# A change to a kernel

A Trainium2 kernel in raw Bass. Each change is traced through the code before it is run; then its result is given, and at the end why.

## The inputs

From the reference program:

~~~python
kernel_name = 'mk_gnn_preln_d2_gnn_r32_82bd08'
~~~

The reference program's inputs, by name, type and shape:

~~~text
x: float32 [50000, 128]
src: int32 [50000]
dst: int32 [50000]
edge_attr_64: float32 [50000, 64]
edge_weight: float32 [50000]
node_vec: float32 [50000]
L0_gnn_W0: float32 [128, 128]
L0_gnn_b0: float32 [128]
L0_gnn_W1: float32 [128, 128]
L0_gnn_b1: float32 [128]
L0_gnn_W2: float32 [128, 128]
L0_gnn_b2: float32 [128]
L0_gnn_g0: float32 [128]
L0_gnn_be0: float32 [128]
L0_gnn_g1: float32 [128]
L0_gnn_be1: float32 [128]
L1_gnn_Wt: float32 [1, 64]
L1_gnn_bt: float32 [64]
L1_gnn_Wq1: float32 [128, 128]
L1_gnn_bq1: float32 [128]
L1_gnn_Wk1: float32 [128, 128]
L1_gnn_bk1: float32 [128]
L1_gnn_Wv1: float32 [128, 128]
L1_gnn_bv1: float32 [128]
L1_gnn_We1: float32 [128, 128]
L1_gnn_Wskip1: float32 [128, 128]
L1_gnn_bskip1: float32 [128]
L1_gnn_Wq2: float32 [128, 128]
L1_gnn_bq2: float32 [128]
L1_gnn_Wk2: float32 [128, 128]
L1_gnn_bk2: float32 [128]
L1_gnn_Wv2: float32 [128, 128]
L1_gnn_bv2: float32 [128]
L1_gnn_We2: float32 [128, 128]
L1_gnn_Wskip2: float32 [128, 128]
L1_gnn_bskip2: float32 [128]
~~~

## The kernel

This version passes the check below. Parts that the changes do not touch are left out, as marked.

~~~python
import math
from contextlib import ExitStack
import concourse.bass as bass
from concourse import mybir
F32 = mybir.dt.float32
BF16 = mybir.dt.bfloat16
I32 = mybir.dt.int32
U32 = mybir.dt.uint32
ALU = mybir.AluOpType
ACT = mybir.ActivationFunctionType
AX = mybir.AxisListType
P = 128
NJ = 8
EG = 7
# ... lines 15 to 18 left out
W0COLS = 132
BIG = 1.0e38
ZPARTS = 14
# ... lines 22 to 25 left out
class Steps:
# ... lines 27 to 30 left out
    def mark(self, ins):
        ins.then_inc(self.sem, 1)
        self.k += 1
# ... lines 34 to 39 left out
def fresh_semaphores(nc, st, names, primed=None, gpsimd_dma=()):
    assert len(names) <= len(st.pool)
    nc.gpsimd.sem_clear(range(st.pool[0].num, st.pool[-1].num + 1))
    sems = dict(zip(names, st.pool))
    for name, credit in (primed or {}).items():
        nc.gpsimd.sem_inc(sems[name], credit)
    nc.all_engine_barrier()
    for name in gpsimd_dma:
        sems[name] = st.ctx.enter_context(nc.semaphore(f"{name}_{st.phase}"))
    return sems
def setup_phase(nc, st, a):
    N, E, EC, NR = st.N, st.E, st.EC, st.NR
    full = E // EC
    rest = E - full * EC
    s = fresh_semaphores(nc, st, ["fill", "load", "load2", "zero", "step", "diag", "bc", "diag2", "tri", "msgpad"])
    with ExitStack() as ctx:
        sb = lambda n, sh, d=F32: ctx.enter_context(nc.sbuf_tensor(n, sh, d))
        dst_i = sb("dst_i", [P, EC], I32)
        zeros = st.zeros
        next_i = sb("next_i", [P, 1], I32)
        nextf = sb("nextf", [P, 1])
        lastf = sb("lastf", [P, EC])
        tmp = sb("tmp", [P, EC])
# ... lines 63 to 66 left out
        block = ctx.enter_context(nc.Block())
        n_w = 0
        @block.gpsimd
        def _(pool):
            nc.gpsimd.memset(zeros[:, :], 0.0).then_inc(s["fill"], 1)
# ... lines 72 to 87 left out
        def _(sp):
            nonlocal n_w
            plain = [(st.w[0], a["L0_gnn_W0"]), (st.w[1], a["L0_gnn_W1"]), (st.w[2], a["L0_gnn_W2"])]
            for c in range(2):
                for j, name in enumerate(("Wk", "Wv", "Wq", "Wskip")):
                    plain.append((st.w4[:, c, j * P:(j + 1) * P], a[f"L1_gnn_{name}{c + 1}"]))
                    bias = a[f"L1_gnn_b{name[1:]}{c + 1}"]
                    plain.append((st.b4[:, c, j * P:(j + 1) * P],
                                  bias.rearrange("(o n) -> o n", o=1).broadcast_to([P, P])))
                plain.append((st.we[:, c * P:(c + 1) * P], a[f"L1_gnn_We{c + 1}"]))
            for layer in range(3):
                plain.append((st.b0[:, layer, :],
                              a[f"L0_gnn_b{layer}"].rearrange("(o n) -> o n", o=1).broadcast_to([P, P])))
            for j, name in enumerate(("g0", "be0", "g1", "be1")):
                plain.append((st.gb[:, j:j + 1], a[f"L0_gnn_{name}"].rearrange("(n o) -> n o", o=1)))
            TD = st.TD
            plain.append((st.wt[:, :], a["L1_gnn_Wt"].broadcast_to([P, TD])))
            plain.append((st.bt[:, :], a["L1_gnn_bt"].rearrange("(o n) -> o n", o=1).broadcast_to([P, TD])))
            for dst, src in plain:
                sp.dma_start(dst if isinstance(dst, bass.AP) else dst[:, :], src).then_inc(s["load"], 16)
            n_w = st.n_plain = len(plain)
            sp.wait_ge(s["fill"], 11)
            edge_lists = [(st.src_i, a["src"]), (dst_i, a["dst"]), (st.ew, a["edge_weight"])]
            for tile, flat in edge_lists:
                sp.dma_start(tile[0:full, :],
                             flat[0:full * EC].rearrange("(p t) -> p t", t=EC)).then_inc(s["load2"], 16)
                sp.dma_start(tile[full:full + 1, 0:rest],
                             flat[full * EC:E].rearrange("(o t) -> o t", o=1)).then_inc(s["load2"], 16)
            with nc.allow_non_contiguous_dma(reason="one element per partition"):
                sp.dma_start(next_i[0:full, :],
                             a["dst"][EC:EC + (full - 1) * EC + 1:EC].rearrange("(p o) -> p o", o=1)
                             ).then_inc(s["load2"], 16)
            G, tail = st.NGROUPS - 1, st.TAILP
            nvv = st.nv[:, :].rearrange("p (g j) -> p g j", j=NJ)
            sp.dma_start(nvv[:, 0:G, :],
                         a["node_vec"][0:G * P * NJ].rearrange("(g p j) -> p g j", p=P, j=NJ)
                         ).then_inc(s["load2"], 16)
            sp.dma_start(nvv[0:tail, G, :],
                         a["node_vec"][G * P * NJ:N].rearrange("(p j) -> p j", j=NJ)).then_inc(s["load2"], 16)
            sp.wait_ge(s["load"], 16 * n_w)
            sp.wait_ge(s["load2"], 16 * 9)
        @block.scalar
        def _(act):
            act.dma_start(st.msg[0:E, :].rearrange("(p r) d -> p (r d)", p=16),
                          a["edge_attr_64"].rearrange("(p r) d -> p (r d)", p=16),
                          max_dma_last_dim=32768).then_inc(st.filled, 16)
            act.wait_ge(s["fill"], 11)
# ... lines 135 to 148 stand in the diff
            chain.start(0)
            def link(ins):
                chain.mark(ins)
                chain.wait(dve)
            dve.wait_ge(s["load2"], 16 * 9)
            dve.wait_ge(s["load"], 16 * st.n_plain)
            link(nc.vector.tensor_copy(st.dstf[:, :], dst_i[:, :]))
            link(nc.vector.tensor_copy(nextf[:, :], next_i[:, :]))
            link(nc.vector.memset(st.cont[:, 0:1], 0.0))
            link(nc.vector.tensor_tensor(st.cont[:, 1:EC], st.dstf[:, 1:EC], st.dstf[:, 0:EC - 1], ALU.is_equal))
            link(nc.vector.memset(st.contn[:, EC - 1:EC], 0.0))
            link(nc.vector.tensor_scalar(st.contn[:, 0:EC - 1], st.cont[:, 1:EC], 1.0, None, ALU.mult))
            link(nc.vector.tensor_tensor(lastf[:, 0:EC - 1], st.dstf[:, 0:EC - 1], st.dstf[:, 1:EC], ALU.not_equal))
            link(nc.vector.tensor_tensor(lastf[:, EC - 1:EC], st.dstf[:, EC - 1:EC], nextf[:, :], ALU.not_equal))
            link(nc.vector.tensor_scalar(tmp[:, :], lastf[:, :], -float(NO_NODE), float(NO_NODE),
                                         ALU.mult, ALU.add))
            link(nc.vector.tensor_tensor(tmp[:, :], tmp[:, :], st.dstf[:, :], ALU.add))
            link(nc.vector.tensor_copy(st.sidx_i[:, :], tmp[:, :]))
            link(nc.vector.tensor_scalar(tmp[:, :], st.dstf[:, :], float(N - 1), None, ALU.min))
            link(nc.vector.tensor_copy(st.qidx_i[:, :], tmp[:, :]))
            link(nc.vector.tensor_scalar(st.pen[:, :], st.cont[:, :], BIG, -BIG, ALU.mult, ALU.add))
            link(nc.vector.tensor_scalar(st.penn[:, :], st.contn[:, :], BIG, -BIG, ALU.mult, ALU.add))
            first, last = st.dstf[:, 0:1], st.dstf[:, EC - 1:EC]
            link(nc.vector.tensor_scalar(st.in_first[:, :], st.dstf[:, :], first, None, ALU.is_equal))
            link(nc.vector.tensor_scalar(st.in_last[:, :], st.dstf[:, :], last, None, ALU.is_equal))
            link(nc.vector.tensor_tensor(ends[:, 0:1], first, last, ALU.not_equal))
            link(nc.vector.tensor_scalar(st.two_ended[:, :], ends[:, 0:1], 1.0, None, ALU.mult))
            link(nc.vector.tensor_tensor(ends[:, 1:2], ends[:, 0:1], lastf[:, EC - 1:EC], ALU.max))
            link(nc.vector.tensor_scalar(ends[:, 2:3], ends[:, 1:2], -float(NO_NODE), float(NO_NODE),
                                         ALU.mult, ALU.add))
            link(nc.vector.tensor_tensor(ends[:, 3:4], ends[:, 2:3], first, ALU.add))
            link(nc.vector.tensor_copy(st.carry_to[:, :], ends[:, 3:4]))
            link(nc.vector.tensor_copy(st.carry_from[:, :], first))
            dve.wait_ge(s["tri"], 2)
            link(nc.vector.tensor_scalar(diag[:, 0, :], st.ident[:, :], first, None, ALU.mult))
            chain.mark(nc.vector.tensor_scalar(diag[:, 1, :], st.ident[:, :], last, None, ALU.mult))
            dve.sem_inc(s["diag2"], 1)
            chain.wait(dve)
            nc.vector.memset(ends[:, 0:1], 0.0).then_inc(s["diag"], 1)
            dve.wait_ge(s["bc"], 1)
            for m, (row, col) in enumerate(((0, first), (1, first), (0, last), (1, last))):
                link(nc.vector.tensor_scalar(st.same[:, m, :], st.psA[:, 0, row * P:(row + 1) * P], col, None,
                                             ALU.is_equal))
            link(nc.vector.tensor_tensor(st.carry[:, :], st.same[:, 2, :], st.tri[:, :], ALU.mult))
            k3 = slice(0, 3)
            part = lambda m: bits[k3, m, :]
            b4 = st.b4[k3, :, :].rearrange("p c n -> p (c n)")
            link(nc.vector.tensor_copy(part(0), b4))
            link(nc.vector.tensor_tensor(left[k3, :], b4, part(0), ALU.subtract))
            link(nc.vector.tensor_copy(part(1), left[k3, :]))
            link(nc.vector.tensor_tensor(left[k3, :], left[k3, :], part(1), ALU.subtract))
            link(nc.vector.tensor_copy(part(2), left[k3, :]))
            b3 = st.bias3[k3, :, :].rearrange("p c n -> p (c n)")
            link(nc.vector.tensor_scalar(b3, part(0), st.ident[k3, 0:1], None, ALU.mult))
            for m in (1, 2):
                link(nc.vector.scalar_tensor_tensor(b3, part(m), st.ident[k3, m:m + 1], b3, ALU.mult, ALU.add))
            link(nc.vector.memset(st.ones3[:, :], 1.0))
            link(nc.vector.tensor_scalar(st.pen_same[:, :, :], st.same[:, :, :], BIG, -BIG, ALU.mult, ALU.add))
        @block.tensor
        def _(pe):
            pe.wait_ge(s["diag"], 1)
            nc.tensor.matmul(st.psA[:, 0, 0:P], st.ones[:, :], diag[:, 0, :], start=True, stop=True)
            nc.tensor.matmul(st.psA[:, 0, P:2 * P], st.ones[:, :], diag[:, 1, :],
                             start=True, stop=True).then_inc(s["bc"], 1)
def pipelined(eng, groups, stages, hi=None):
    deepest = max(lag for _, lag in stages)
    lo = -(-deepest // 2)
    hi = groups // 2 if hi is None else hi
    def step(k):
        for body, lag in stages:
            if 0 <= k - lag < groups:
                body(k - lag, (k - lag) % 2, (k - lag) // 2)
    for k in range(2 * lo):
        step(k)
    with eng.Fori(lo, hi) as pair:
        for c in range(2):
            for body, lag in stages:
                d = (c - lag) // 2
                body(2 * pair + (c - lag), (c - lag) % 2, pair + d if d else pair)
    for k in range(2 * hi, groups + deepest):
        step(k)
def node_phase(nc, st, kind, agg=None, add=None, resid=None, bias=None, w=None, wide=None, affine=None,
               stores=(), final=None, first_table=False):
# ... lines 232 to 249 stand in the diff
    ycols = W0COLS if kind == "deg" else P
    grouped = lambda t: t.rearrange("(g p j) d -> p g j d", p=P, j=NJ)
    with ExitStack() as ctx:
        sb = lambda n, sh, d=F32: ctx.enter_context(nc.sbuf_tensor(f"{n}_{st.phase}", sh, d))
        A = sb("A", [P, 2, NJ, acols]) if agg is not None else None
        Y = sb("Y", [P, 2, NJ, ycols]) if add is not None else None
        X = sb("X", [P, 2, NJ, P]) if resid is not None else None
        Z = sb("Z", [P, 2, NJ, P])
        S = sb("S", [P, 2, NJ, P]) if sage else Z
        nrm = sb("nrm", [P, 2, NJ, P]) if norm else Z
        bn = sb("bn", [P, 2, NJ, 6])
# ... lines 261 to 291 stand in the diff
                sp.wait_ge(s["z_out"], g + 1)
                if final.shape[0] == N and isinstance(g, int) and g == G:
                    sp.dma_start(final[G * P * NJ:N, :].rearrange("(p j) d -> p j d", j=NJ),
                                 Z[0:st.TAILP, slot, :, :]).then_inc(z_stored[slot], 16)
                else:
                    dst = grouped(final[0:G * P * NJ, :]) if final.shape[0] == N else grouped(final)
                    sp.dma_start(dst[:, bass.ds(g, 1), :, :].rearrange("p g j d -> p g (j d)"),
                                 Z[:, slot:slot + 1, :, :].rearrange("p g j d -> p g (j d)")
                                 ).then_inc(z_stored[slot], 16)
            def z_retire(g, slot, i):
                sp.wait_ge(z_stored[slot], 16 * (i + 1))
                sp.sem_inc(s["z_free"], 1)
# ... lines 304 to 311 stand in the diff
                    sp.wait_ge(s["y_out_odd"], (g + 1) * (units // 2) + 2)
                else:
                    sp.wait_ge(s["y_out"], (g + 1) * units + 4)
                if first_table:
                    sp.wait_ge(s["nv_put"], g + 1)
                for table, lo, hi in stores:
                    sp.dma_start(grouped(table)[:, bass.ds(g, 1), :, :].rearrange("p g j d -> p (g j) d"),
                                 O[:, slot, :, lo:hi]).then_inc(stored[slot], 16)
# ... lines 320 to 334 stand in the diff
                pool.wait_ge(loaded[slot], 16 * nload * (i + 1))
                if sage:
                    pool.wait_ge(s["taken"], g + 1)
                elif kind == "conv":
                    pool.wait_ge(s["tposed"], g * NJ + NJ)
                elif kind == "first":
                    pool.wait_ge(s["normed"], g * NJ + NJ)
                else:
                    pool.wait_ge(s["z_free"], g + 1)
                if kind == "first":
# ... lines 345 to 351 stand in the diff
                    pool.sem_inc(s["fence"], 1)
                    ins = nc.gpsimd.tensor_tensor(
                        S[:, slot, :, :], S[:, slot, :, :],
                        st.inv[:, bass.ds(g * NJ, NJ)].unsqueeze(2).broadcast_to([P, NJ, P]), ALU.mult)
                ins.then_inc(s["z_ready"], 1)
            pipelined(pool, G + 1, [(body, 0)])
        @block.vector
        def _(dve):
            if first_table:
                for slot in range(2):
                    nc.vector.memset(O[:, slot, :, P + 1:W0COLS], 1.0).then_inc(s["ones"], 1)
                dve.wait_ge(s["ones"], 2)
            chain = Steps(s["step"], (4 if kind == "deg" else 0)
                          + (2 * NJ - 1 if norm else 0))
            chain_b = Steps(s["step_b"], 1)
            bcast = lambda ap: ap.unsqueeze(2).broadcast_to([P, NJ, P])
# ... lines 368 to 378 stand in the diff
                    chain.mark(nc.vector.tensor_scalar(st.inv[:, bass.ds(g * NJ, NJ)], inv[:, slot, :], 1.0, None,
                                                       ALU.mult))
                    chain.wait(dve)
                if sage:
                    dve.wait_ge(s["normed"], g * NJ + NJ)
                    if final is not None:
                        dve.wait_ge(s["z_free"], g + 1)
                    shift = st.b0[:, bias, :].unsqueeze(1).broadcast_to([P, NJ, P])
                    if kind == "deg":
                        nc.vector.tensor_tensor(z, S[:, slot, :, :], bcast(st.inv[:, bass.ds(g * NJ, NJ)]),
                                                ALU.mult).then_inc(s["taken"], 1)
                        dve.wait_ge(s["taken"], g + 3)
                        chain.mark(nc.vector.tensor_tensor(z, z, shift, ALU.add))
                        chain.wait(dve)
                    else:
# ... lines 394 to 400 stand in the diff
                    for j in range(NJ):
                        chain.mark(nc.vector.bn_stats(bn[:, slot, j, :], Z[:, slot, j, :]))
                    chain.wait(dve)
                    dve.sem_inc(s["fence"], 1)
                    for j in range(NJ):
                        ins = nc.vector.bn_aggr(mv[:, slot, j, :], bn[:, slot, j, :])
                        if j < NJ - 1:
                            chain.mark(ins)
                    ins.then_inc(s["stats"], 1)
                    chain.wait(dve)
                chain.end()
            def normalise(g, slot, i):
                chain_b.start(g)
                dve.wait_ge(s["std"], g + 1)
                chain_b.mark(nc.vector.reciprocal(rstd[:, slot, :], std[:, slot, :]))
                chain_b.wait(dve)
                dve.wait_ge(s["tposed"], g * NJ + NJ)
                for j in range(NJ):
                    nc.vector.tensor_scalar(nrm[:, slot, j, :], Z[:, slot, j, :], mv[:, slot, j, 0:1],
                                            rstd[:, slot, j:j + 1], ALU.subtract,
                                            ALU.mult).then_inc(s["normed"], 1)
            def products_out(g, slot, i):
                dve.wait_ge(s["o_free"], g + 1)
                for u in range(0, units, 2):
                    dve.wait_ge(s["y_done"], g * units + u + 1 + 2 * units)
                    nc.vector.tensor_tensor(O[:, slot, u, :], psB[:, u % 4, :], st.b4[:, wide, :],
                                            ALU.add).then_inc(s["y_out"], 1)
            def node_vec_out(g, slot, i):
                dve.wait_ge(s["o_free"], g + 1)
                nc.vector.tensor_scalar(O[:, slot, :, P], st.nv[:, bass.ds(g * NJ, NJ)], 1.0, None,
                                        ALU.mult).then_inc(s["nv_put"], 1)
            stages = [(statistics, 0)] if norm or kind == "final" else []
            if norm:
                stages.insert(0 if kind == "first" else 1, (normalise, 1))
            if first_table:
                stages.append((node_vec_out, 2))
            if wide_n:
                stages.append((products_out, 2 if norm else 0))
            pipelined(dve, G + 1, stages)
        if kind == "final":
            return
        @block.scalar
        def _(act):
            def deviation(g, slot, i):
                act.wait_ge(s["stats"], g + 1)
                act.activation(std[:, slot, :], mv[:, slot, :, 1], ACT.Sqrt,
                               bias=st.eps[:, 0:1]).then_inc(s["std"], 1)
            def features(g, slot, i):
                for half in range(2):
                    act.wait_ge(s["tposed"], g * NJ + (half + 1) * HALF + 2 * NJ)
                    act.wait_ge(s["y_done"], g * units + units)
                    out = hT[:, slot, half * BANK:(half + 1) * BANK]
                    src = psA[:, 2 * slot + half, :]
                    if kind == "conv":
                        ins = act.activation(out, src, ACT.Copy)
                    elif affine is None:
                        ins = act.activation(out, src, ACT.Relu)
                    else:
                        ins = act.activation(out, src, ACT.Relu, scale=st.gb[:, affine:affine + 1],
                                             bias=st.gb[:, affine + 1:affine + 2])
                    ins.then_inc(s["h_ready"], 1)
            def products_out(g, slot, i):
                act.wait_ge(s["o_free"], g + 1)
                for u in range(units):
                    act.wait_ge(s["y_done"], g * units + u + 1 + 2 * units)
                    act.activation(O[:, slot, HALF * u:HALF * (u + 1), 0:P],
                                   psB[:, 2 * slot + u, :].rearrange("p (j d) -> p j d", d=P),
                                   ACT.Copy).then_inc(s["y_out"], 1)
            def odd_products_out(g, slot, i):
                act.wait_ge(s["o_free"], g + 1)
# ... lines 471 to 476 stand in the diff
        @block.tensor
        def _(pe):
            def transposes(g, slot, i):
                if norm:
                    pe.wait_ge(s["normed"], g * NJ + NJ + 2 * NJ)
                else:
                    pe.wait_ge(s["z_ready"], g + 3)
                pe.wait_ge(s["h_ready"], g * 2 + 2)
                for j in range(NJ):
                    nc.tensor.transpose(psA[:, 2 * slot + j // HALF, (j % HALF) * P:(j % HALF + 1) * P],
                                        nrm[:, slot, j, :], st.ident[:, :]).then_inc(s["tposed"], 1)
            def products(g, slot, i):
                for u in range(units):
                    if u % (units // 2) == 0:
                        pe.wait_ge(s["h_ready"], g * 2 + u // (units // 2) + 1 + 4)
                    if wide_n:
                        pe.wait_ge(s["y_out_odd" if u % 2 else "y_out"], g * (units // 2) + u // 2 + 1)
                    else:
                        pe.wait_ge(s["y_out"], g * units + u + 1)
                    if wide_n:
                        odd = u % 2 == 1
                        ins = nc.tensor.matmul(psB[:, u % 4, :], hT[:, slot, u * P:(u + 1) * P],
                                               st.w4[:, wide, :], start=True, stop=not odd)
                        if odd:
                            ins = nc.tensor.matmul(psB[:, u % 4, :], st.ones3[:, :], st.bias3[:, wide, :],
                                                   start=False, stop=True)
                    else:
                        for j in range(HALF):
                            t = u * HALF + j
                            ins = nc.tensor.matmul(psB[:, 2 * slot + u, j * P:(j + 1) * P],
                                                   hT[:, slot, t * P:(t + 1) * P], st.w[w][:, :],
                                                   start=True, stop=True)
                    ins.then_inc(s["y_done"], 1)
            pipelined(pe, G + 1, [(transposes, 0), (products, 1)])
def edge_groups(eng, total, body):
    with eng.Fori(0, total // 2) as i:
        for slot in range(2):
            body(2 * i + slot, slot, i)
def segment_sum_phase(nc, st, table, cols, agg, embed=False, take_rel=False, weighted=None):
    EC, NG = st.EC, st.EC // EG
    TD, MD = st.TD, st.MD
    names = ["idx_copied", "sidx_copied", "fence", "summed", "rel", "start",
             "msg0", "msg1", "step", "ang", "tenc", "tposed", "eat", "e_done", "e_out", "e_st0", "e_st1",
             "v0", "v1", "weighted", "tail",
             "sums_free", "eb_free"]
    primed = dict(summed=2 * EG, sums_free=2, rel=2, weighted=2, tenc=2, ang=2, tposed=2 * EG,
# ... lines 523 to 526 left out
    with ExitStack() as ctx:
        sb = lambda n, sh, d=F32: ctx.enter_context(nc.sbuf_tensor(f"{n}_{st.phase}", sh, d))
# ... lines 529 to 540 left out
        block = ctx.enter_context(nc.Block())
        @block.gpsimd
        def _(pool):
            def gathers(g, slot):
# ... lines 545 to 547 left out
                pool.sem_inc(s["fence"], 1)
# ... lines 549 to 551 left out
                pool.sem_inc(s["fence"], 1)
                for j in range(EG):
                    nc.gpsimd.indirect_dma_start(rows[:, slot, j, :], None, table[:, :],
                                                 bass.IndirectOffsetOnAxis(gidx[:, slot, j:j + 1], 0)
                                                 ).then_inc(rows_in[slot], 16)
            def retire(slot, i):
                pool.wait_ge(scat[slot], 16 * EG * (i + 1))
                pool.sem_inc(s["sums_free"], 1)
            def scatters(g, slot, midway=None):
# ... lines 561 to 564 left out
                pool.sem_inc(s["fence"], 1)
                for j in range(EG):
                    if j == 3 and midway is not None:
                        retire(*midway)
                    nc.gpsimd.indirect_dma_start(agg[:, :], bass.IndirectOffsetOnAxis(sidx[:, slot, j:j + 1], 0),
# ... lines 570 to 592 left out
        def _(dve):
            nc.vector.memset(sums[:, 1, EG - 1, :], 0.0).then_inc(s["start"], 1)
            dve.wait_ge(s["start"], 1)
            chain = Steps(s["step"], 6)
            def body(g, slot, i):
# ... lines 598 to 617 left out
                if embed:
# ... lines 619 to 621 left out
                    chain.mark(nc.vector.tensor_tensor(
# ... lines 623 to 625 left out
                    chain.mark(nc.vector.tensor_tensor(
                        a, a, st.bt[:, :].unsqueeze(1).broadcast_to([P, EG, TD]), ALU.add))
                    chain.wait(dve)
                    chain.mark(nc.vector.tensor_scalar(turn[:, :, :], a, 1.0 / (2 * math.pi), MAGIC,
                                                       ALU.mult, ALU.add))
                    chain.wait(dve)
                    chain.mark(nc.vector.tensor_scalar(turn[:, :, :], turn[:, :, :], MAGIC, None, ALU.subtract))
                    chain.wait(dve)
                    chain.mark(nc.vector.scalar_tensor_tensor(a, turn[:, :, :], -TWO_PI_HI, a, ALU.mult, ALU.add))
                    chain.wait(dve)
                    chain.mark(nc.vector.scalar_tensor_tensor(a, turn[:, :, :], -TWO_PI_LO, a, ALU.mult, ALU.add))
# ... lines 637 to 641 left out
            nc.vector.tensor_copy(st.tail[:, 0:cols], sums[:, 1, EG - 1, :]).then_inc(s["tail"], 1)
# ... lines 643 to 653 left out
        def _(sp):
            def load(g, slot):
                sp.dma_start(EA[:, slot, :, TD:TD + MD],
                             st.msg.rearrange("(p t) d -> p t d", p=P)[:, bass.ds(g * EG, EG), :]
                             ).then_inc(msg_in[slot], 16)
# ... lines 659 to 663 left out
            def load_next_then_store(g, slot):
                sp.wait_ge(s["tposed"], EG * g + EG + 2 * EG)
                load(g + 2, slot)
                store(g, slot)
            def retire(slot, i):
                sp.wait_ge(e_st[slot], 32 * (i + 1))
                sp.sem_inc(s["eb_free"], 1)
            load(0, 0)
            load(1, 1)
# ... lines 673 to 686 left out
        def _(act):
            def body(g, slot, i):
                act.wait_ge(s["ang"], g + 3)
                act.wait_ge(s["tposed"], EG * g + EG)
                act.activation(EA[:, slot, :, 0:TD], ang[:, slot, :, :], ACT.Sin, scale=-1.0,
                               bias=st.half_pi[:, 0:1]).then_inc(s["tenc"], 1)
                for half in range(2):
                    n = (4 if half == 0 else EG - 4) * P
                    act.wait_ge(s["tposed"], EG * g + (4 if half == 0 else EG) + 2 * EG)
# ... lines 696 to 707 left out
        def _(pe):
            def body(g, slot, i):
# ... lines 710 to 712 left out
                for j in range(EG):
                    nc.tensor.transpose(psA[:, 2 * slot + j // 4, (j % 4) * P:(j % 4 + 1) * P],
                                        EA[:, slot, j, :], st.ident[:, :]).then_inc(s["tposed"], 1)
                for b in range(4):
# ... lines 717 to 719 left out
                    for j in range(2 * b, min(2 * b + 2, EG)):
                        ins = nc.tensor.matmul(psB[:, b, (j % 2) * 2 * P:(j % 2 + 1) * 2 * P],
                                               eaT[:, slot, j * P:(j + 1) * P], st.we[:, :],
                                               start=True, stop=True)
                    ins.then_inc(s["e_done"], 1)
            edge_groups(pe, NG, body)
def carry_phase(nc, st, agg, cols):
    s = fresh_semaphores(nc, st, ["c", "sum"], gpsimd_dma=("got", "put"))
    with ExitStack() as ctx:
        row = ctx.enter_context(nc.sbuf_tensor(f"row_{st.phase}", [P, cols], F32))
        block = ctx.enter_context(nc.Block())
        @block.tensor
        def _(pe):
            nc.tensor.matmul(st.psA[:, 0, 0:cols], st.carry[:, :], st.tail[:, 0:cols],
                             start=True, stop=True).then_inc(s["c"], 1)
        @block.gpsimd
        def _(pool):
            nc.gpsimd.indirect_dma_start(row[:, :], None, agg[:, :],
# ... lines 738 to 740 left out
            nc.gpsimd.indirect_dma_start(agg[:, :], bass.IndirectOffsetOnAxis(st.carry_to[:, 0:1], 0),
# ... lines 742 to 749 left out
def score_phase(nc, st, conv):
    EC, NG = st.EC, st.EC // EG
    names = ["idx_copied", "fence", "scored", "v_ready", "step", "e0", "e1", "v_st0", "v_st1", "v_free"]
# ... lines 753 to 756 left out
    with ExitStack() as ctx:
        sb = lambda n, sh, d=F32: ctx.enter_context(nc.sbuf_tensor(f"{n}_{st.phase}", sh, d))
# ... lines 759 to 764 left out
        block = ctx.enter_context(nc.Block())
        @block.gpsimd
        def _(pool):
            def body(g, slot, i):
                pool.wait_ge(s["scored"], g + 1)
                pool.sem_inc(s["fence"], 1)
# ... lines 771 to 774 left out
                pool.sem_inc(s["fence"], 1)
# ... lines 776 to 784 left out
        def _(sp):
            def load(g, slot):
                sp.dma_start(Eb[:, slot, :, :], st.e[conv][:, bass.ds(g * EG, EG), :]).then_inc(e_in[slot], 16)
# ... lines 788 to 790 left out
            def store_then_load(g, slot):
                store(g, slot)
                sp.wait_ge(s["scored"], g + 3)
                load(g + 2, slot)
            def retire(slot, i):
                sp.wait_ge(v_st[slot], 16 * (i + 1))
                sp.sem_inc(s["v_free"], 1)
            load(0, 0)
            load(1, 1)
# ... lines 800 to 813 left out
        def _(dve):
            chain = Steps(s["step"], 3)
            def body(g, slot, i):
# ... lines 817 to 823 left out
                chain.mark(nc.vector.tensor_tensor(k, k, Eb[:, slot, :, :], ALU.add))
                chain.wait(dve)
                chain.mark(nc.vector.tensor_tensor(Q[:, slot, :, :], k, Q[:, slot, :, :], ALU.mult))
                chain.wait(dve)
                chain.mark(nc.vector.tensor_reduce(
                    dots[:, slot, :], Q[:, slot, :, :].rearrange("p t (h c) -> p (t h) c", h=HEADS),
                    AX.X, ALU.add))
# ... lines 831 to 836 left out
def softmax_phase(nc, st):
    EC = st.EC
    s = fresh_semaphores(nc, st, ["step", "d", "m", "e", "x", "t", "u"])
    H = HEADS
    with ExitStack() as ctx:
        sb = lambda n, sh, d=F32: ctx.enter_context(nc.sbuf_tensor(f"{n}_{st.phase}", sh, d))
        fwd = sb("fwd", [P, H, EC])
        seg = sb("seg", [P, H, EC])
# ... lines 845 to 849 left out
        pen_in = sb("pen_in", [P, 2, EC])
        out_of = sb("out_of", [P, 2, EC])
        block = ctx.enter_context(nc.Block())
        inside = (st.in_first, st.in_last)
        @block.vector
        def _(dve):
            chain = Steps(s["step"], 999)
            chain.start(0)
            def link(ins):
                chain.mark(ins)
# ... lines 860 to 865 left out
            for h in range(H):
# ... lines 867 to 871 left out
                link(nc.vector.tensor_scalar(diag[:, H + h, :], st.ident[:, :], seg[:, h, EC - 1:EC], None,
# ... lines 873 to 876 left out
            for side in range(2):
# ... lines 878 to 882 left out
                link(nc.vector.tensor_reduce(both[:, side, :], cand[:, side, :, :], AX.X, ALU.max))
# ... lines 884 to 902 left out
            link(nc.vector.tensor_scalar(part[:, H:2 * H], seg[:, :, EC - 1], st.two_ended[:, 0:1], None,
# ... lines 904 to 921 left out
        def _(pe):
            pe.wait_ge(s["d"], 1)
            for side in range(2):
                for h in range(H):
                    ins = nc.tensor.matmul(st.psA[:, side, h * P:(h + 1) * P], st.ones[:, :],
                                           diag[:, side * H + h, :], start=True, stop=True)
            ins.then_inc(s["m"], 1)
            pe.wait_ge(s["t"], 1)
            for side in range(2):
                for other in range(2):
                    mask = st.same[:, 2 * other + side, :]
                    ins = nc.tensor.matmul(st.psB[:, 0, side * H:(side + 1) * H], mask,
                                           part[:, other * H:(other + 1) * H],
                                           start=(other == 0), stop=(other == 1))
            ins.then_inc(s["u"], 1)
def build(nc, a, out):
    st = State()
    st.N, D = a["x"].shape
    st.E = a["src"].shape[0]
    st.MD = a["edge_attr_64"].shape[1]
    st.TD = a["L1_gnn_Wt"].shape[1]
    assert D == P and st.TD + st.MD == P
    st.NGROUPS = -(-st.N // (P * NJ))
    st.NR = st.NGROUPS * P * NJ
    st.TAILP = (st.N - (st.NGROUPS - 1) * P * NJ) // NJ
    st.EC = -(-st.E // (P * 2 * EG)) * 2 * EG
    assert st.TAILP * NJ == st.N - (st.NGROUPS - 1) * P * NJ and st.NGROUPS % 2 == 1
    assert st.E // st.EC == P - 1 and st.NR < NO_NODE and st.NR == P * st.EC
    EC, NR, N = st.EC, st.NR, st.N
    dram = lambda n, sh: nc.dram_tensor(n, sh, F32, kind="Internal").ap()
    st.msg = dram("msg_padded", [P * EC, st.MD])
    table0 = dram("table0", [NR, W0COLS])
    table1, table2 = dram("table1", [NR, P]), dram("table2", [NR, P])
    st.agg0, st.agg = dram("agg0", [NR, W0COLS]), dram("agg", [NR, P])
    x1 = dram("x1", [NR, P])
    st.kv, st.q, st.skip = dram("kv", [NR, 2 * P]), dram("q", [NR, P]), dram("skip", [NR, P])
    skip2 = dram("skip2", [NR, P])
    st.e = [dram(f"edge_emb{c}", [P, EC, P]) for c in range(2)]
    st.vj = dram("vj", [P, EC, P])
    with ExitStack() as ctx:
        sb = lambda n, sh, d=F32: ctx.enter_context(nc.sbuf_tensor(n, sh, d))
        st.src_i, st.sidx_i, st.qidx_i = sb("src_i", [P, EC], I32), sb("sidx_i", [P, EC], I32), sb("qidx_i", [P, EC], I32)
        st.dstf, st.ew, st.rel = sb("dstf", [P, EC]), sb("ew", [P, EC]), sb("rel", [P, EC])
        st.cont, st.contn, st.pen, st.penn = (sb(n, [P, EC]) for n in ("cont", "contn", "pen", "penn"))
        st.in_first, st.in_last = sb("in_first", [P, EC]), sb("in_last", [P, EC])
        st.nv, st.inv = sb("nv", [P, NR // P]), sb("inv_deg", [P, NR // P])
        st.alpha = sb("alpha", [P, HEADS, EC])
        st.ident, st.tri, st.ones = sb("ident", [P, P]), sb("tri", [P, P]), sb("ones", [P, P])
        st.carry = sb("carry", [P, P])
        st.same, st.pen_same = sb("same", [P, 4, P]), sb("pen_same", [P, 4, P])
        st.tail = sb("tail", [P, W0COLS])
        st.two_ended = sb("two_ended", [P, 1])
        st.carry_to, st.carry_from = sb("carry_to", [P, 1], I32), sb("carry_from", [P, 1], I32)
        st.eps, st.half_pi = sb("eps", [P, 1]), sb("half_pi", [P, 1])
        st.w = [sb(f"w{i}", [P, P]) for i in range(3)]
        st.w4, st.b4 = sb("w4", [P, 2, 4 * P]), sb("b4", [P, 2, 4 * P])
        st.bias3, st.ones3 = sb("bias3", [3, 2, 4 * P], BF16), sb("ones3", [3, P], BF16)
        st.we = sb("we", [P, 2 * P])
        st.b0 = sb("b0", [P, 3, P])
        st.gb = sb("gb", [P, 4])
# ... lines 982 to 988 stand in the diff
        def run(fn, *args, **kw):
            fn(nc, st, *args, **kw)
            nc.all_engine_barrier()
            st.phase += 1
        run(setup_phase, a)
        run(node_phase, "first", resid=a["x"], w=0, stores=[(table0, 0, W0COLS)], first_table=True)
        run(segment_sum_phase, table0, W0COLS, st.agg0, take_rel=True)
        run(carry_phase, st.agg0, W0COLS)
        run(node_phase, "deg", agg=st.agg0, add=table0, bias=0, w=1, affine=0, stores=[(table1, 0, P)])
        run(segment_sum_phase, table1, P, st.agg, embed=True)
        run(carry_phase, st.agg, P)
        run(node_phase, "sage", agg=st.agg, add=table1, bias=1, w=2, affine=2, stores=[(table2, 0, P)])
        run(segment_sum_phase, table2, P, st.agg)
        run(carry_phase, st.agg, P)
        tables = lambda skip: [(st.kv, 0, 2 * P), (st.q, 2 * P, 3 * P), (skip, 3 * P, 4 * P)]
        run(node_phase, "sage", agg=st.agg, add=table2, resid=a["x"], bias=2, wide=0, stores=tables(st.skip),
            final=x1)
        for conv in range(2):
            run(score_phase, conv)
            run(softmax_phase)
            run(segment_sum_phase, None, P, st.agg, weighted=True)
            run(carry_phase, st.agg, P)
            if conv == 0:
                run(node_phase, "conv", agg=st.agg, add=st.skip, wide=1, stores=tables(skip2))
        run(node_phase, "final", agg=st.agg, add=skip2, resid=x1, final=out)
_INS = ["x", "src", "dst", "edge_attr_64", "edge_weight", "node_vec",
        "L0_gnn_W0", "L0_gnn_b0", "L0_gnn_W1", "L0_gnn_b1", "L0_gnn_W2", "L0_gnn_b2",
        "L0_gnn_g0", "L0_gnn_be0", "L0_gnn_g1", "L0_gnn_be1", "L1_gnn_Wt", "L1_gnn_bt",
        "L1_gnn_Wq1", "L1_gnn_bq1", "L1_gnn_Wk1", "L1_gnn_bk1", "L1_gnn_Wv1", "L1_gnn_bv1", "L1_gnn_We1",
        "L1_gnn_Wskip1", "L1_gnn_bskip1", "L1_gnn_Wq2", "L1_gnn_bq2", "L1_gnn_Wk2", "L1_gnn_bk2",
        "L1_gnn_Wv2", "L1_gnn_bv2", "L1_gnn_We2", "L1_gnn_Wskip2", "L1_gnn_bskip2"]
def kernel(**inputs):
    import numpy as _np
    import concourse.bacc as _bacc
    from concourse import mybir as _mybir
    from concourse.bass_utils import run_bass_kernel_spmd as _run
    nc = _bacc.Bacc("TRN2", target_bir_lowering=False, num_devices=1)
    arrays, args = {}, {}
    for name in _INS:
        arr = _np.ascontiguousarray(inputs[name])
        arrays[f"in_{name}"] = arr
        args[name] = nc.dram_tensor(f"in_{name}", arr.shape, _mybir.dt.from_np(arr.dtype), kind="ExternalInput").ap()
    out = nc.dram_tensor("out_0", inputs["x"].shape, F32, kind="ExternalOutput").ap()
    build(nc, args, out)
    r = _run(nc, [arrays], core_ids=[0])
    return r.results[0]["out_0"]
~~~

## The check

Each version is built for the chip and then run in the instruction-level simulator with its race detector on. The run must end, and the outputs must be finite and agree with the reference within bounds. A version can fail by a data race, a semaphore race, a deadlock, NaN or inf, wrong values, a read of memory that it has not written, or a refusal by the build. The simulator fills memory that was never written with NaN and refuses most reads of bytes that still belong to an earlier tile.

## Change 1, to the kernel above

~~~diff
--- before.py
+++ after.py
@@ -135,14 +135,6 @@
             pad = (P * EC - E) * st.MD // 16
             act.dma_start(st.msg[E:P * EC, :].rearrange("(p r) d -> p (r d)", p=16),
                           zeros[0:16, 0:pad]).then_inc(st.filled, 16)
-            n = 0
-            for table, width in ((st.agg0, W0COLS), (st.agg, P)):
-                view = table.rearrange("(p r) d -> p (r d)", p=P)
-                piece = EC * width // ZPARTS
-                for k in range(ZPARTS):
-                    act.dma_start(view[:, k * piece:(k + 1) * piece], zeros[:, 0:piece]).then_inc(st.filled, 16)
-                    n += 1
-            st.fills = n + 2
         @block.vector
         def _(dve):
             chain = Steps(s["step"], 99)
@@ -232,18 +224,19 @@
     N, NR, G = st.N, st.NR, st.NGROUPS - 1
     norm = kind in ("first", "deg", "sage")
     sage = kind in ("deg", "sage")
-    nload = (agg is not None) + (add is not None) + (resid is not None)
+    first = kind == "first"
+    nload = 1 if first else 2
     wide_n = wide is not None
     units = NJ if wide_n else NJ // HALF
     ocols = BANK if wide_n else (W0COLS if first_table else P)
-    names = ["loaded0", "loaded1", "z_ready", "step", "stats", "std", "normed", "tposed", "h_ready", "y_done",
+    names = ["loaded0", "loaded1", "resid0", "resid1", "deg_in", "z_ready", "step", "stats", "std", "normed", "tposed", "h_ready", "y_done",
              "y_out", "nv_put", "stored0", "stored1", "z_out", "z_stored0", "z_stored1", "ones",
              "fence", "o_free", "z_free", "taken", "step_b", "y_out_odd", "z_sum"]
     nst = len(stores)
     primed = dict(z_ready=2, normed=2 * NJ, tposed=2 * NJ, h_ready=4, y_done=2 * units,
                   y_out=2 if wide_n else 4, y_out_odd=2, o_free=2, z_free=2, taken=2)
     s = fresh_semaphores(nc, st, names, primed)
-    loaded = (s["loaded0"], s["loaded1"])
+    loaded, resid_in = (s["loaded0"], s["loaded1"]), (s["resid0"], s["resid1"])
     stored = (s["stored0"], s["stored1"])
     z_stored = (s["z_stored0"], s["z_stored1"])
     acols = W0COLS if kind == "deg" else P
@@ -261,31 +254,23 @@
         mv = sb("mv", [P, 2, NJ, 2])
         std = sb("std", [P, 2, NJ])
         rstd = sb("rstd", [P, 2, NJ])
-        deg1 = sb("deg1", [P, 2, NJ])
+        deg, deg1 = sb("deg", [P, 2, NJ]), sb("deg1", [P, 2, NJ])
         inv = sb("inv", [P, 2, NJ])
         hT = sb("hT", [P, 2, NJ * P]) if kind != "final" else None
         O = sb("O", [P, 2, NJ, ocols]) if kind != "final" else None
         psA, psB = st.psA, st.psB
         block = ctx.enter_context(nc.Block())
-        def load(sp, g, slot, tail):
-            for tile, table in ((A, agg), (Y, add), (X, resid)):
-                if tile is None:
-                    continue
+        summands = [(X, resid)] if first else [(A, agg), (Y, add)]
+        def load(sp, g, slot, tail, tensors, sems):
+            for tile, table in tensors:
                 if table.shape[0] == N and tail:
                     src = table[G * P * NJ:N, :].rearrange("(p j) d -> p j d", j=NJ)
-                    sp.dma_start(tile[0:st.TAILP, slot, :, :], src).then_inc(loaded[slot], 16)
+                    sp.dma_start(tile[0:st.TAILP, slot, :, :], src).then_inc(sems[slot], 16)
                 else:
                     src = grouped(table[0:G * P * NJ, :]) if table.shape[0] == N else grouped(table)
                     sp.dma_start(tile[:, slot:slot + 1, :, :].rearrange("p g j d -> p g (j d)"),
                                  src[:, bass.ds(g, 1), :, :].rearrange("p g j d -> p g (j d)")
-                                 ).then_inc(loaded[slot], 16)
-        def consumed(sp, g):
-            if final is not None:
-                sp.wait_ge(s["z_out"], g + 1)
-            elif sage:
-                sp.wait_ge(s["taken"], g + 3)
-            else:
-                sp.wait_ge(s["z_ready"], g + 3)
+                                 ).then_inc(sems[slot], 16)
         @block.sync
         def _(sp):
             def z_out(g, slot, i):
@@ -304,8 +289,18 @@
             def load_next(g, slot, i):
                 if isinstance(g, int) and g + 2 > G:
                     return
-                consumed(sp, g)
-                load(sp, g + 2, slot, isinstance(g, int) and g + 2 == G)
+                if sage:
+                    sp.wait_ge(s["z_sum"], g + 1)
+                    if kind == "deg":
+                        sp.wait_ge(s["deg_in"], g + 1)
+                else:
+                    sp.wait_ge(s["z_ready"], g + 3)
+                load(sp, g + 2, slot, isinstance(g, int) and g + 2 == G, summands, loaded)
+            def load_next_resid(g, slot, i):
+                if isinstance(g, int) and g + 2 > G:
+                    return
+                sp.wait_ge(s["z_out"], g + 1)
+                load(sp, g + 2, slot, isinstance(g, int) and g + 2 == G, [(X, resid)], resid_in)
             def y_out(g, slot, i):
                 if wide_n:
                     sp.wait_ge(s["y_out"], (g + 1) * (units // 2) + 2)
@@ -320,15 +315,18 @@
             def y_retire(g, slot, i):
                 sp.wait_ge(stored[slot], 16 * nst * (i + 1))
                 sp.sem_inc(s["o_free"], 1)
-            load(sp, 0, 0, False)
-            load(sp, 1, 1, False)
-            stages = [(z_out, 0), (z_retire, 1)] if final is not None else []
-            stages.append((load_next, 0))
+            for g in range(2):
+                load(sp, g, g, False, summands, loaded)
+                if final is not None:
+                    load(sp, g, g, False, [(X, resid)], resid_in)
+            stages = [(load_next, 0)]
+            if final is not None:
+                stages += [(z_out, 1), (load_next_resid, 1), (z_retire, 2)]
             if nst:
-                stages += [(y_out, 2), (y_retire, 3)]
+                stages += [(y_out, 3), (y_retire, 4)]
             pipelined(sp, G + 1, stages, hi=(G - 2) // 2)
             if first_table:
-                sp.wait_ge(st.filled, 16 * st.fills)
+                sp.wait_ge(st.filled, 16 * (2 * ZPARTS + 2))
         @block.gpsimd
         def _(pool):
             def body(g, slot, i):
@@ -345,7 +343,13 @@
                     pool.sem_inc(s["fence"], 1)
                     ins = nc.gpsimd.tensor_copy(Z[:, slot, :, :], X[:, slot, :, :])
                 else:
+                    if kind == "deg":
+                        pool.sem_inc(s["fence"], 1)
+                        nc.gpsimd.tensor_copy(deg[:, slot, :], A[:, slot, :, P + 1]).then_inc(s["deg_in"], 1)
                     ins = nc.gpsimd.tensor_tensor(S[:, slot, :, :], A[:, slot, :, 0:P], Y[:, slot, :, 0:P], ALU.add)
+                if kind == "deg":
+                    ins.then_inc(s["z_sum"], 1)
+                    return
                 if kind == "sage":
                     ins.then_inc(s["z_sum"], 1)
                     pool.wait_ge(s["z_sum"], g + 1)
@@ -368,11 +372,13 @@
             def statistics(g, slot, i):
                 chain.start(g)
                 z = Z[:, slot, :, :]
-                dve.wait_ge(s["z_ready"], g + 3)
-                if kind in ("deg", "final"):
-                    dve.wait_ge(loaded[slot], 16 * nload * (i + 1))
                 if kind == "deg":
-                    chain.mark(nc.vector.tensor_scalar(deg1[:, slot, :], A[:, slot, :, P + 1], 1.0, None, ALU.add))
+                    dve.wait_ge(s["z_sum"], g + 1)
+                    dve.wait_ge(s["deg_in"], g + 1)
+                else:
+                    dve.wait_ge(s["z_ready"], g + 3)
+                if kind == "deg":
+                    chain.mark(nc.vector.tensor_scalar(deg1[:, slot, :], deg[:, slot, :], 1.0, None, ALU.add))
                     chain.wait(dve)
                     chain.mark(nc.vector.reciprocal(inv[:, slot, :], deg1[:, slot, :]))
                     chain.wait(dve)
@@ -394,7 +400,7 @@
                         nc.vector.tensor_tensor(z, S[:, slot, :, :], shift, ALU.add).then_inc(s["taken"], 1)
                         dve.wait_ge(s["taken"], g + 3)
                 if resid is not None and kind != "first":
-                    dve.wait_ge(loaded[slot], 16 * nload * (i + 1))
+                    dve.wait_ge(resid_in[slot], 16 * (i + 1))
                     nc.vector.tensor_tensor(z, z, X[:, slot, :, :], ALU.add).then_inc(s["z_out"], 1)
                     dve.wait_ge(s["z_out"], g + 1)
                 if norm:
@@ -471,6 +477,13 @@
                 for u in range(1, units, 2):
                     act.wait_ge(s["y_done"], g * units + u + 1 + 2 * units)
                     act.activation(O[:, slot, u, :], psB[:, u % 4, :], ACT.Copy).then_inc(s["y_out_odd"], 1)
+            if first_table:
+                for table, width in ((st.agg0, W0COLS), (st.agg, P)):
+                    view = table.rearrange("(p r) d -> p (r d)", p=P)
+                    piece = st.EC * width // ZPARTS
+                    for k in range(ZPARTS):
+                        act.dma_start(view[:, k * piece:(k + 1) * piece], st.zeros[:, 0:piece]
+                                      ).then_inc(st.filled, 16)
             stages = [(deviation, 0), (features, 1)] if norm else [(features, 0)]
             stages.append((odd_products_out, 2 if norm else 1) if wide_n else (products_out, 2))
             pipelined(act, G + 1, stages)
@@ -982,7 +995,7 @@
         st.wt, st.bt = sb("wt", [P, st.TD]), sb("bt", [P, st.TD])
         st.psA = ctx.enter_context(nc.psum_tensor("psA", [P, 4, BANK], F32))
         st.psB = ctx.enter_context(nc.psum_tensor("psB", [P, 4, BANK], F32))
-        st.pool = [ctx.enter_context(nc.semaphore(f"phase_sem{i}")) for i in range(30)]
+        st.pool = [ctx.enter_context(nc.semaphore(f"phase_sem{i}")) for i in range(34)]
         st.phase, st.ctx = 0, ctx
         st.zeros = sb("zeros", [P, EC * W0COLS // ZPARTS])
         st.filled = ctx.enter_context(nc.semaphore("filled"))
~~~

### Trace

1. The diff, hunk by hunk.
   - Setup loses the 28 zero-fill DMAs on `st.agg0` and `st.agg`, and `st.fills`.
   - Node-phase head: `nload = 1 if first else 2`; new semaphores `resid0`, `resid1`, `deg_in`.
   - Tiles and loads: new tile `deg` [P,2,8]; `load` takes tensors and semaphores; `consumed` is removed.
   - `load_next` waits on `z_sum` (and `deg_in`) or `z_ready`; new `load_next_resid`.
   - SP stages: `load_next` goes first at lag 0, `z_out` and `load_next_resid` sit at lag 1, `z_retire` at 2, `y_out` at 3, `y_retire` at 4.
   - Pool: for "deg", column P+1 of A is copied to `deg`, the sum increments `z_sum`, then return.
   - DVE statistics: "deg" waits on `z_sum` and `deg_in`; the residual add waits on `resid_in`.
   - ACT of the first node phase issues the fills; the semaphore pool grows from 30 to 34.

2. Are the fills still complete before use? Setup issues two DMAs on `st.filled` (msg body and pad), and the first node phase issues 2 x 14 = 28. SP waits for `16 * (2 * ZPARTS + 2)` = 480 = 16 x 30. That is the full total, and the Trainium skill's DMA page says only the full increment means that the data landed. `agg0` is first scattered into in the next phase, after the barrier. `st.zeros` was written in setup, one phase earlier; its reader there stands behind `fill`. This closes.

3. Do the names and sizes fit? The list has 13 + 8 + 7 = 28 names, under 34. `deg` adds 2 x 8 x 4 = 64 bytes per partition. `nload` matches `summands`: X alone for "first", A and Y otherwise, each adding 16. Trip i of a slot waits for 16 x nload x (i+1), and the next load into that slot comes only after Pool consumed this one, so no increments mix.

4. "deg": are A, Y, S and `deg` protected? Pool waits for `loaded`, then `taken >= g+1` (primed 2). Group 2 therefore needs one real `taken`, from statistics(0). That increment sits on `z = S * inv`, after `deg1` read `deg[slot]` with `chain.wait`, so overwriting `deg` or S at g+2 is ordered. DVE waits `z_sum >= g+1` and `deg_in >= g+1`; both start at 0 and are incremented once per group. SP refills A and Y only after both counts. `z_ready` is no longer raised in "deg", but `deviation` waits on `stats` and the norm branch of `transposes` on `normed`. The removed `loaded` wait on DVE is covered because DVE now reads `deg`, not A. Nothing open here.

5. Residual X: `load_next_resid(g)` waits `z_out >= g+1`, which the add reading X increments, then loads g+2. DVE waits `16 * (i + 1)` on that slot's semaphore. The tail form applies to integer g with g+2 == G, which falls in the epilogue because the loop stops at hi = (G-2)//2. This holds.

6. Does the new lag order stall SP in the third "sage" phase, which has `final`? At step k, `load_next(k)` needs `z_sum` of body k, hence `taken` of statistics(k-2). That needs `z_free >= k-1`, with 2 primed: k-3 retires, the last being group k-4. `z_retire(k-4)` runs at step k-2. For `o_free`, DVE must first pass products_out(k-5), which needs `o_free >= k-4`, so y_retire(k-7), run at step k-3. Later in step k, `z_out(k-1)` needs statistics(k-1), so z_retire(k-3), run at step k-1, and `resid_in` of k-1, loaded at step k-2. All sources lie in earlier SP steps, so this phase moves.

7. "conv": `load_next(k)` needs Pool body k, which waits on `tposed` of group k-2. PE first finishes products(k-4), whose outputs need `o_free >= k-3`, so retires through k-6; `y_retire(k-6)` runs at step k-2. No cycle.

8. "final" is the remaining kind. It is not sage, conv or first, so Pool takes the last branch: `pool.wait_ge(s["z_free"], g + 1)`. `z_free` is primed to 2 and is otherwise raised only by `z_retire` on SP. `load_next` takes its `else` branch: `sp.wait_ge(s["z_ready"], g + 3)`, with `z_ready` primed to 2 and raised once per Pool body. Stages are load_next 0, z_out 1, load_next_resid 1, z_retire 2; deepest is 2, so lo = 1.
   - Step 0: load_next(0) waits z_ready 3. Body 0 needs z_free 1 and has 2; it runs, and group 2 is loaded.
   - Step 1: load_next(1) waits z_ready 4. Body 1 needs z_free 2 and has it; group 3 is loaded. Then z_out(0) stores group 0 and load_next_resid(0) follows. z_retire(-1) is skipped.
   - Step 2: load_next(2) waits z_ready 5, so body 2 must finish. Body 2 waits z_free 3, so one real retire is needed: z_retire(0). That call has lag 2 and stands at the end of step 2, behind load_next(2) in the same SP stream.

9. Could something release this cycle? `load_next` returns early only for integer g with g+2 > G. `st.NR == P * st.EC` gives NGROUPS = EC/8, and EC is a multiple of 14, so NGROUPS is a multiple of 7 and G is at least 6. If step 2 falls inside the loop, g is symbolic and the early return does not apply at all. The store of group 0 raises `z_stored0`, but only `z_retire` turns that into `z_free`. In the earlier order `z_out` and `z_retire` (lag 1) preceded `load_next`, so z_retire(1) came before load_next(2). SP now waits on Pool and Pool on a later SP instruction.

10. Weighing: fills, counts, "deg" copies, residual loads and the other phases close. The cycle in the last node phase is met on every schedule at step 2: z_ready stays at 4 against 5 and z_free at 2 against 3. No certain earlier fault was found in the printed lines. The forecast is a deadlock in the "final" phase.

Verdict before the run: it deadlocks (chance of passing: 3 in 100).

### Result

The version deadlocked.

~~~text
DeadlockException: Deadlock detected!
simulate(): machine quiescent with 6 timeline(s) still parked — deadlock:
  Core 0: PL waits for SP, SP waits for PL.
  The program has branches, so an instruction said to be still to come may never run.
  Core 0: PL is stuck at I-8185 (TensorTensor, kernel.py:349): phase_sem23 (Sem123) is 2 and must be >= 3. SP I-8121 (EventSemaphore, just before kernel.py:271) would add 1, but comes 8 instructions after I-8575, where SP is stuck; 6 more instructions would add to it.
  Core 0: SP is stuck at I-8575 (FusedRegOps, just before kernel.py:271): phase_sem5 (Sem105) is 4 and must be >= 5. PL I-8185 (TensorTensor, kernel.py:349) adds 1 on each pass of its loop, and PL is stuck in that loop at I-8185; 2 more instructions would add to it.
  Core 0: PE is stuck at I-8237 (EventSemaphore): barrier_Pool_Activation_PE_DVE_SP_release (Sem97) is 0 and must be >= 1. PL I-8244 (EventSemaphore) would add 4, but comes 10 instructions after I-8185, where PL is stuck; 1 more instruction would add to it.
  Core 0: ACT is stuck at I-8235 (EventSemaphore): barrier_Pool_Activation_PE_DVE_SP_release (Sem97) is 0 and must be >= 1. PL I-8244 (EventSemaphore) would add 4, but comes 10 instructions after I-8185, where PL is stuck; 1 more instruction would add to it.
  Core 0: DVE is stuck at I-8583 (FusedRegOps, just before kernel.py:404): phase_sem5 (Sem105) is 4 and must be >= 5. PL I-8185 (TensorTensor, kernel.py:349) adds 1 on each pass of its loop, and PL is stuck in that loop at I-8185; 2 more instructions would add to it.
~~~

## Trying a fix

Step 8 found it: phase_sem23 is z_free, 2 against 3 for Pool; phase_sem5 is z_ready, 4 against 5 for SP and DVE. A repair can put z_retire(k-2) ahead of load_next(k); its store was already issued in step k-1, so the lags can stay.

~~~diff
--- before.py
+++ after.py
@@ -320,7 +320,7 @@
                 if final is not None:
                     load(sp, g, g, False, [(X, resid)], resid_in)
-            stages = [(load_next, 0)]
+            stages = [(z_retire, 2), (load_next, 0)] if final is not None else [(load_next, 0)]
             if final is not None:
-                stages += [(z_out, 1), (load_next_resid, 1), (z_retire, 2)]
+                stages += [(z_out, 1), (load_next_resid, 1)]
             if nst:
                 stages += [(y_out, 3), (y_retire, 4)]
~~~

At step 2, z_retire(0) waits only for the store issued at step 1 and raises z_free to 3, so body 2 runs and z_ready reaches 5; each later step repeats this. The third "sage" phase only gets its retire earlier. The next store on the same slot still follows the retire, so no count mixes. No semaphore or space is added. What remains is a race or wrong value in the last phase that the deadlock hid. Chance of passing: 93 in 100.

The patched version passed the check.

The run confirms the new order in the simulator; the patched version was not run on a chip. The patch cures the fault and keeps the lags of change 1. It also touches the third "sage" phase, where step 6 shows the order was not needed: there `load_next(k)` now stands behind the landing of the store of group k-2. The new order under `kind == "final"` alone would leave that phase as change 1 made it; this was not run.

## Why change 1 failed

The rule comes from the code: a wait cannot be met by an increment behind it in its own stream, whether it is direct or, as here, passes through Pool. After the priming, only `z_retire` returns the credit. Before the change, `z_out` and `z_retire` headed the SP stages, so the credit came back ahead of `load_next`. A chip would hang too, by that same program order; not run.

The trace in hindsight. The forecast of the trace was right, and for the right cause. Step 8 decided it, and it holds. Step 9 closed the escape and holds too: G is at least 6, so step 2 lies in the loop, where g is symbolic and the early return cannot apply.

Recounted: 28 names under 34 semaphores, 30 DMAs on `st.filled` (28 fills and 2 from setup) giving 480, and the retire lags of steps 6 and 7.

The pass of the patched version agrees in the simulator with steps 2 to 5 and 7. It leaves the phases without `final` as change 1 made them. In the third "sage" phase `z_retire` now comes earlier in its step, so that pass does not test the order that step 6 traced. The run of change 1 does test it for a stall: Pool waits on `z_free` only in the "final" phase, so that run had already passed the third "sage" phase and its barrier. Step 2's "behind `fill`" leans partly on left-out setup lines.

To carry over. When a change reorders or delays the stages of a software pipeline on one engine, list for each phase kind the credits that a stage's wait needs, directly or through other engines. Where the primed counts do not cover a credit and a stage on the same engine returns it, check that this return comes earlier in that engine's stream than the wait.
